# A change to a kernel

A Trainium2 kernel in raw Bass. Each change is traced through the code before it is run; then its result is given, and at the end why.

## The inputs

From the reference program:

~~~python
kernel_name = 'mk_adj_resnorm_d4_adj_r2_585aa7'
~~~

The reference program's inputs, by name, type and shape:

~~~text
x: float32 [128, 128, 128]
adj: float32 [128, 128, 128]
nodemask: float32 [128, 128]
L1_gnn_weight: float32 [5, 128, 128]
L1_gnn_w_ih: float32 [384, 128]
L1_gnn_w_hh: float32 [384, 128]
L1_gnn_b_ih: float32 [384]
L1_gnn_b_hh: float32 [384]
L2_gnn_W: float32 [128, 128]
L2_gnn_b: float32 [128]
L3_gnn_W_rel: float32 [128, 128]
L3_gnn_b_rel: float32 [128]
L3_gnn_W_root: float32 [128, 128]
L3_gnn_ln_gamma: float32 [128]
L3_gnn_ln_beta: float32 [128]
~~~

## The kernel

This version passes the check below. Parts that the changes do not touch are left out, as marked.

~~~python
from contextlib import ExitStack
import concourse.bass as bass
from concourse import mybir
F32 = mybir.dt.float32
F16 = mybir.dt.float16
I32 = mybir.dt.int32
ALU = mybir.AluOpType
ACT = mybir.ActivationFunctionType
AX = mybir.AxisListType
P = 128
C = 4
G = 4
W = C * P
BG = G * C
EPS = 1e-5
TINY_SQ = 1e-30
ATANH_MAX = 1.0 - 1e-7
BALL_MAX = 1.0 - 0.004
SERIES_BELOW = 0.25
SCALE_EXP = 8
PRE_IN, PRE_ART, PRE_XT, PRE_MM, PRE_BALL, PRE_V, PRE_LN, PRE_X1, PRE_X1T = 0, 4, 6, 7, 11, 12, 16, 17, 19
PRE_DINV = 10
POST_V2, POST_LN2, POST_X2, POST_X2T, POST_H, POST_Y = 0, 4, 6, 7, 8, 9
POST_LN3, POST_X3, POST_H3, POST_AGG, POST_CONV, POST_LN4, POST_OUT = 13, 15, 16, 17, 19, 23, 25
ART_STEPS = 22
BALL_STEPS = 5
LN_STEPS = 9
LN3_STEPS = 13
def build(nc, x, adj, nodemask, weight, w_ih, w_hh, b_ih, b_hh, w2, b2, w_rel, b_rel, w_root, gamma, beta, out):
    NB = x.shape[0] // BG
    L = weight.shape[0]
    S = L * G
    SN = S - G
    LOOP0, LOOP1 = 2, NB - 2
    with ExitStack() as ctx:
        def sb(name, shape, dt=F32):
            return ctx.enter_context(nc.sbuf_tensor(name, shape, dt))
        def pb(name, dt=F32):
            return ctx.enter_context(nc.psum_tensor(name, [P, 2048 // mybir.dt.size(dt)], dt))
        def sem(name):
            return ctx.enter_context(nc.semaphore(name))
        def sems(name, n):
            return [sem(f"{name}{i}") for i in range(n)]
        ident = sb("ident", [P, P])
        ident16 = sb("ident16", [P, P], F16)
# ... lines 46 to 54 left out
        down = sb("down", [P, 3])
        bi = sb("bi", [P, 3])
        bh = sb("bh", [P, 3])
        bias_rz = sb("bias_rz", [P, 3])
# ... lines 59 to 94 left out
        n_st = sb("n_st", [P, G, 2, C, P], F16)
        h_st = sb("h_st", [P, G, W])
        hh_st = sb("hh_st", [P, G, W], F16)
        hl_st = sb("hl_st", [P, G, W], F16)
        agg_hi = sb("agg_hi", [P, 2, W], F16)
        agg_lo = sb("agg_lo", [P, 2, W], F16)
        r_s = sb("r_s", [P, 2, W])
        z_s = sb("z_s", [P, 2, W])
        t_s = sb("t_s", [P, 2, W])
        c_s = sb("c_s", [P, 2, W])
        d_s = sb("d_s", [P, 2, W])
# ... lines 106 to 122 left out
        p_hn, p_r, p_in, p_z, p_agg = (pb(f"p_{n}") for n in ("hn", "r", "in", "z", "agg"))
        p_nt = pb("p_nt", F16)
# ... lines 125 to 151 left out
        def ge(eng, s, value):
            if not isinstance(value, int) or value > 0:
                eng.wait_ge(s, value)
        def live(batch):
            return not isinstance(batch, int) or 0 <= batch < NB
        def due(b, t, first, ahead):
            for g in range(G):
                if (first + g) % S == t:
                    batch = b + ahead - (first + g) // S
                    if live(batch):
                        yield batch, g
        def due_batch(b, t, first, ahead):
            batch = b + ahead - first // S
            return [batch] if first % S == t and live(batch) else []
        def earlier(b, t, back):
            batch, slot = (b, t - back) if t >= back else (b - 1, t - back + S)
            return [(batch, slot)] if live(batch) else []
        def following(b, t):
            batch, slot = (b, t + 1) if t < S - 1 else (b + 1, 0)
            return [(batch, slot)] if live(batch) else []
        def run(eng, slot):
            for b in range(-1, LOOP0):
                for t in range(S):
                    slot(b, t)
            with eng.Fori(LOOP0, LOOP1) as b:
                for t in range(S):
                    slot(b, t)
            for b in range(LOOP1, NB + 2):
                for t in range(S):
                    slot(b, t)
        def graphs(row):
            return row[:, :].unsqueeze(1).broadcast_to([P, C, P])
        def columns(small, g):
            return small[:, C * g:C * g + C].unsqueeze(2).broadcast_to([P, C, P])
        def col(small, g, c):
            return small[:, C * g + c:C * g + c + 1]
        RSTD, SHIFT, VAR = 6, 7, 5
        def ln_dve(dve, st, ln, step, steps, batch, st_done):
            me, mo, qe, qo = st[:, :, 1], st[:, :, 4], st[:, :, 2], st[:, :, 5]
            ge(dve, st_done, G * batch + G)
            dve.tensor_tensor(ln[:, 0], me, mo, ALU.add).then_inc(step, 1)
            dve.tensor_tensor(ln[:, 1], me, mo, ALU.subtract).then_inc(step, 1)
            dve.tensor_tensor(ln[:, 2], qe, qo, ALU.add).then_inc(step, 1)
            ge(dve, step, steps * batch + 2)
            dve.tensor_tensor(ln[:, 3], ln[:, 1], ln[:, 1], ALU.mult).then_inc(step, 1)
            ge(dve, step, steps * batch + 4)
            dve.scalar_tensor_tensor(out=ln[:, 4], in0=ln[:, 3], scalar=P / 4.0, in1=ln[:, 2],
                                     op0=ALU.mult, op1=ALU.add).then_inc(step, 1)
            ge(dve, step, steps * batch + 5)
            dve.tensor_scalar(ln[:, VAR], ln[:, 4], 1.0 / P, None, ALU.mult).then_inc(step, 1)
            ge(dve, step, steps * batch + 6)
            dve.tensor_scalar(ln[:, 8], ln[:, VAR], EPS, None, ALU.add).then_inc(step, 1)
        def ln_pool(pool, ln, step, steps, batch, after=7):
            ge(pool, step, steps * batch + after)
            pool.tensor_tensor(ln[:, RSTD], ln[:, 8], half16[:, 1], ALU.pow).then_inc(step, 1)
        def ln_shift(dve, ln, step, steps, batch):
            ge(dve, step, steps * batch + steps - 1)
            dve.scalar_tensor_tensor(out=ln[:, SHIFT], in0=ln[:, 0], scalar=-0.5, in1=ln[:, RSTD],
                                     op0=ALU.mult, op1=ALU.mult).then_inc(step, 1)
        SET_MASK, SET_W2, SET_V = 4, 5, 9
        block = ctx.enter_context(nc.Block())
        @block.sync
        def _(sp):
            def load_x(at, g):
                src = x[bass.ds(at, C), :, :].rearrange("c n d -> n c d")
                sp.dma_start(x_in[:, g], src).then_inc(x_loaded[g], 16)
            def load_adj(at, g):
                src = adj[bass.ds(at, C), :, :].rearrange("c i j -> i c j")
                sp.dma_start(adj_in[:, g], src).then_inc(adj_loaded[g], 16)
# ... lines 221 to 223 left out
            loads = [
                (w_ih_n[:, :, :], w_ih.rearrange("(k p) c -> p k c", p=P)),
                (weight_n[:, :, :], weight.rearrange("l d c -> d l c")),
                (w_hh_n[:, :, :], w_hh.rearrange("(k p) c -> p k c", p=P)),
                (bi[:, :], b_ih.rearrange("(k p) -> p k", p=P)),
                (bh[:, :], b_hh.rearrange("(k p) -> p k", p=P)),
                (mask_n[:, :], nodemask),
# ... lines 231 to 240 left out
            def counts(*values):
                return [v if isinstance(v, int) else sp.compute_val(v) for v in values]
            def slot(b, t):
                for q, g in due(b, t, POST_OUT, -1):
                    at, rows = counts(q * BG + C * g, G * q + g + 1)
                    ge(sp, out_ready, rows)
                    dst = out[bass.ds(at, C), :, :].rearrange("c n d -> n c d")
                    sp.dma_start(dst, v4[:, g]).then_inc(out_stored[g], 16)
                if t == 5 and live(b):
                    at, read = counts(b * BG, G * b)
                    ge(sp, s_set_act, SET_MASK)
                    ge(sp, v2_done, read)
                    sp.dma_start(mask_post[:, :], maskT[:, bass.ds(at, BG)]).then_inc(mask_in, 16)
                    for g in range(G):
                        x1_there, = counts(G * b + g + 1)
                        ge(sp, x1_ready, x1_there)
                        sp.dma_start(x1_post[:, g], x1_pre[:, g]).then_inc(x1_post_in[g], 16)
                if t >= S - G - 1 and t < S - 1 and live(b + 2):
                    g = t - (S - G - 1)
                    at, read = counts((b + 2) * BG + C * g, G * (b + 1) + g + 1)
                    ge(sp, v1_done, read)
                    load_x(at, g)
                if t >= S - G:
                    g = t - (S - G)
                    if live(b + 2):
                        at, read = counts((b + 2) * BG + C * g, G * (b + 1) + g + 1)
                        ge(sp, linked_ready, read)
                        load_adj(at, g)
                    if live(b):
                        read, there = counts(G * (b - 1) + g + 1, 16 * (b + 1))
                        ge(sp, agg3_ps, read)
                        ge(sp, adjT_mid_in[g], there)
                        sp.dma_start(adjT_post[:, g], adjT_mid[:, g]).then_inc(adjT_post_in[g], 16)
                    if live(b + 1):
                        moved, there = counts(16 * (b + 1), G * (b + 1) + g + 1)
                        ge(sp, adjT_post_in[g], moved)
                        ge(sp, adjT_ready, there)
                        sp.dma_start(adjT_mid[:, g], adjT_pre[:, g]).then_inc(adjT_mid_in[g], 16)
# ... lines 279 to 282 left out
        def _(pool):
            pool.memset(ident[:, :], 0.0).then_inc(s_const, 1)
            pool.memset(ident16[:, :], 0.0).then_inc(s_const, 1)
            pool.memset(offdiag[:, :], 1.0).then_inc(s_const, 1)
            pool.memset(half16[:, 0], 0.5).then_inc(s_const, 1)
            pool.memset(half16[:, 1], -0.5).then_inc(s_const, 1)
            pool.wait_ge(s_const, 5)
            for tile, fill in ((ident, 1.0), (ident16, 1.0), (offdiag, 0.0)):
                pool.affine_select(out=tile[:, :], in_=tile[:, :], compare_op=ALU.not_equal, fill=fill, base=0,
                                   pattern=[[-1, P]], channel_multiplier=1).then_inc(s_const, 1)
            pool.wait_ge(s_const, 8)
            def slot(b, t):
                for m, u in earlier(b, t, 1):
                    h_old = h_first if u < G else h_st
                    ge(pool, cand_ready, S * m + u + 1)
                    pool.tensor_tensor(d_s[:, u % 2], h_old[:, u % G], c_s[:, u % 2], ALU.subtract).then_inc(d_ready, 1)
                for q, g in due(b, t, POST_H, -1):
                    ge(pool, dinv_post_done, q + 1)
                    ge(pool, h2b_done, G * q + g + 1)
                    pool.tensor_tensor(h2[:, g % 2], h2[:, g % 2], columns(dinv_post, g), ALU.mult)\
                        .then_inc(h2s_ready, 1)
                for q in due_batch(b, t, POST_LN2 + 1, -1):
                    ln_pool(pool, ln2, ln2_step, LN_STEPS, q)
                for q in due_batch(b, t, POST_LN3 + 1, -1):
                    pool.tensor_tensor(ln3[:, 10], ln3[:, 9], half16[:, 1], ALU.pow).then_inc(ln3_step, 1)
                for q in due_batch(b, t, POST_LN4 + 1, -1):
                    ln_pool(pool, ln4, ln4_step, LN_STEPS, q)
                for p in due_batch(b, t, PRE_LN + 1, 1):
                    ln_pool(pool, ln1, ln1_step, LN_STEPS, p)
                for p in due_batch(b, t, PRE_DINV, 1):
                    ge(pool, degree_done, G * p + G)
                    ge(pool, dinv_mid_done, p)
                    pool.tensor_tensor(dinv_pre[:, :], degree[:, :], half16[:, 1], ALU.pow).then_inc(dinv_pre_done, 1)
                for p, g in due(b, t, PRE_X1 + 1, 1):
                    ge(pool, n_first_hi, G * p + g + 1)
                    pool.tensor_tensor(n_first[:, g, 1], x1_pre[:, g], n_first[:, g, 0], ALU.subtract)\
                        .then_inc(n_first_lo, 1)
                for p, g in due(b, t, PRE_X1T, 1):
                    ge(pool, hh_first_ready, G * p + g + 1)
                    pool.tensor_tensor(hl_first[:, g], h_first[:, g], hh_first[:, g], ALU.subtract)\
                        .then_inc(hl_first_ready, 1)
                for m, u in earlier(b, t, 1):
                    if u < SN:
                        ge(pool, hh_ready, SN * m + u + 1)
                        pool.tensor_tensor(hl_st[:, u % G], h_st[:, u % G], hh_st[:, u % G], ALU.subtract)\
                            .then_inc(hl_ready, 1)
                for p, g in due(b, t, PRE_IN, 1):
                    ge(pool, adj_loaded[g], 16 * (p + 1))
                    ge(pool, degree_done, G * p + g - 1)
                    pool.tensor_tensor(adj_off[:, g % 2], adj_in[:, g], graphs(offdiag), ALU.mult)\
                        .then_inc(adj_off_done, 1)
                for p, g in due(b, t, PRE_XT, 1):
                    ge(pool, art_step, ART_STEPS * (p + 1))
                    ge(pool, sup_ps, G * p + g - 1)
                    pool.tensor_tensor(x_tan[:, g % 2], x_in[:, g], columns(tan_scale, g), ALU.mult)\
                        .then_inc(x_tan_ready, 1)
                for q, g in due(b, t, POST_H3, -1):
                    ge(pool, h3g_done, G * q + g + 1)
                    pool.tensor_tensor(h3[:, g % 2], h3[:, g % 2], graphs(beta_row), ALU.add).then_inc(h3_ready, 1)
                for p in due_batch(b, t, PRE_ART, 1):
                    ge(pool, art_step, ART_STEPS * p + 1)
                    pool.tensor_tensor(art[:, 1], art[:, 0], half16[:, 0], ALU.pow).then_inc(art_step, 1)
                for p in due_batch(b, t, PRE_BALL, 1):
                    ge(pool, ball_step, BALL_STEPS * p + 1)
                    pool.tensor_tensor(ball[:, 1], ball[:, 0], half16[:, 0], ALU.pow).then_inc(ball_step, 1)
                for q in due_batch(b, t, POST_LN3, -1):
                    ln_pool(pool, ln3, ln3_step, LN3_STEPS, q, 10)
            run(pool, slot)
        @block.scalar
        def _(act):
            act.wait_ge(s_set_pe, 1)
            act.activation(w_ihT[:, :, :].rearrange("p k c -> p (k c)"), p_hn[:, 0:3 * P], ACT.Copy).then_inc(s_set_act, 1)
            act.wait_ge(s_set_pe, 2)
            act.activation(weightT[:, 0:W], p_r[:, :], ACT.Copy).then_inc(s_set_act, 1)
            act.wait_ge(s_set_pe, 3)
            act.activation(weightT[:, W:L * P], p_in[:, 0:L * P - W], ACT.Copy).then_inc(s_set_act, 1)
            act.wait_ge(s_set_pe, 4)
            act.activation(maskT[:, :], p_z[:, 0:P], ACT.Copy).then_inc(s_set_act, 1)
            act.wait_ge(s_set_pe, 5)
            act.activation(w2T[:, :], p_z[:, P:2 * P], ACT.Copy).then_inc(s_set_act, 1)
            for k in range(3):
                act.wait_ge(s_set_pe, 6 + k)
                act.activation(vT[:, k, 0:W], (p_hn, p_r, p_in)[k][:, :], ACT.Copy).then_inc(s_set_act, 1)
            act.wait_ge(s_set_pe, 9)
            act.activation(vT[:, :, W:L * P], p_agg[:, 0:3 * P].rearrange("p (k c) -> p k c", k=3), ACT.Copy)\
                .then_inc(s_set_act, 1)
            for l in range(L + 1):
                act.wait_ge(s_set_pe, 10 + l)
                hi = v_hi[:, l] if l < L else u_hi[:, :, :]
                act.activation(hi, (p_a, p_b)[l % 2][:, 0:3 * P].rearrange("p (k c) -> p k c", k=3), ACT.Copy)\
                    .then_inc(s_set_act, 1)
            def apply(dst, src, ln, g, done):
                for c in range(C):
                    last = act.activation(dst[:, g, c], src[:, g, c], ACT.Identity, bias=col(ln[:, SHIFT], g, c),
                                          scale=col(ln[:, RSTD], g, c))
                last.then_inc(done, 1)
            def slot(b, t):
                for m, u in following(b, t):
                    ge(act, agg_ps, S * m + u + 1)
                    act.activation(agg_hi[:, u % 2], p_agg[:, :], ACT.Copy).then_inc(agg_hi_ready, 1)
                for p, g in due(b, t, PRE_X1T, 1):
                    ge(act, x1T_ps, G * p + g + 1)
                    act.activation(h_first[:, g], p_a[:, :], ACT.Copy).then_inc(h_first_ready, 1)
                    act.activation(hh_first[:, g], p_a[:, :], ACT.Copy).then_inc(hh_first_ready, 1)
                for p, g in due(b, t, PRE_MM, 1):
                    ge(act, sup_ps, G * p + g + 1)
                    act.activation(v1[:, g], p_a[:, :].rearrange("p (c d) -> p c d", c=C), ACT.Copy)\
                        .then_inc(sup_ready, 1)
                for p in due_batch(b, t, PRE_BALL + 1, 1):
                    ge(act, ball_step, BALL_STEPS * p + 2)
                    act.activation(ball[:, 2], ball[:, 1], ACT.Tanh).then_inc(ball_step, 1)
                if live(b):
                    ge(act, gates_ps, 4 * (S * b + t) + 2)
                    act.activation(r_s[:, t % 2], p_r[:, :], ACT.Sigmoid, bias=bias_rz[:, 0:1], scale=down[:, 0:1])\
                        .then_inc(r_ready, 1)
                for m, u in earlier(b, t, 1):
                    if u < SN:
                        ge(act, h_done, S * m + u + 1)
                        act.activation(hh_st[:, u % G], h_st[:, u % G], ACT.Copy).then_inc(hh_ready, 1)
                if live(b):
                    ge(act, gates_ps, 4 * (S * b + t) + 4)
                    act.activation(z_s[:, t % 2], p_z[:, :], ACT.Sigmoid, bias=bias_rz[:, 1:2], scale=down[:, 1:2])\
                        .then_inc(z_ready, 1)
                    ge(act, t2_done, S * b + t + 1)
                    act.activation(c_s[:, t % 2], t_s[:, t % 2], ACT.Tanh, bias=bi[:, 2:3], scale=down[:, 2:3])\
                        .then_inc(cand_ready, 1)
                for p in due_batch(b, t, PRE_ART + 1, 1):
                    ge(act, art_step, ART_STEPS * p + 7)
                    act.activation(art[:, 8], art[:, 7], ACT.Ln).then_inc(art_ln_done, 1)
                for q, g in due(b, t, POST_X2, -1):
                    ge(act, ln2_step, LN_STEPS * (q + 1))
                    apply(res, res, ln2, g, x2_ready)
                for q, g in due(b, t, POST_X3, -1):
                    ge(act, ln3_step, LN3_STEPS * (q + 1))
                    apply(res, res, ln3, g, x3_ready)
                for p, g in due(b, t, PRE_X1, 1):
                    ge(act, ln1_step, LN_STEPS * (p + 1))
                    ge(act, x1_post_in[g], 16 * p)
                    apply(x1_pre, v1, ln1, g, x1_ready)
                    ge(act, x1_ready, G * p + g + 1)
                    act.activation(n_first[:, g, 0], x1_pre[:, g], ACT.Copy).then_inc(n_first_hi, 1)
                for p, g in due(b, t, PRE_IN, 1):
                    ge(act, x_loaded[g], 16 * (p + 1))
# ... lines 426 to 438 left out
                for p, g in due(b, t, PRE_IN, 1):
                    ge(act, adjT_ps, G * p + g + 1)
                    ge(act, adjT_mid_in[g], 16 * p)
                    act.activation(adjT_pre[:, g].rearrange("p c i -> p (c i)"), p_a[:, :], ACT.Copy)\
                        .then_inc(adjT_ready, 1)
                for q, g in due(b, t, POST_X2T, -1):
                    ge(act, x2T_ps, G * q + g + 1)
                    ge(act, h2_ps, G * q + g - 1)
                    act.activation(x2T[:, g % 2], p_b[:, :], ACT.Copy).then_inc(x2T_ready, 1)
                for q, g in due(b, t, POST_AGG, -1):
                    ge(act, h3T_ps, G * q + g + 1)
                    ge(act, conv_ps, G * q + g - 1)
                    act.activation(h3T[:, g % 2], p_a[:, :], ACT.Copy).then_inc(h3T_ready, 1)
                    ge(act, agg3_ps, G * q + g + 1)
                    act.activation(agg3[:, g % 2], p_b[:, :], ACT.Copy).then_inc(agg3_ready, 1)
            run(act, slot)
        @block.vector
        def _(dve):
# ... lines 457 to 466 left out
            dve.wait_ge(s_set_dve, 4)
            down_i, up_i = down[:, :].bitcast(I32), up[:, :].bitcast(I32)
            dve.tensor_scalar(down_i, up_i, 0x7F800000, None, ALU.bitwise_and).then_inc(s_set_dve, 1)
            dve.wait_ge(s_set_dve, 5)
            dve.tensor_scalar(up_i, down_i, -1.0, float((254 + SCALE_EXP) << 23), ALU.mult, ALU.add).then_inc(s_set_dve, 1)
            dve.wait_ge(s_set_dve, 6)
            dve.tensor_scalar(down_i, up_i, -1.0, float(254 << 23), ALU.mult, ALU.add).then_inc(s_set_dve, 1)
            for k in range(3):
                dve.tensor_scalar(vT[:, k], vT[:, k], up[:, k:k + 1], None, ALU.mult).then_inc(s_set_dve, 1)
                dve.tensor_scalar(w_hh_n[:, k], w_hh_n[:, k], up[:, k:k + 1], None, ALU.mult).then_inc(s_set_dve, 1)
            dve.wait_ge(s_w[3], 16)
            dve.wait_ge(s_w[4], 16)
            dve.tensor_tensor(bias_rz[:, :], bi[:, :], bh[:, :], ALU.add).then_inc(s_set_dve, 1)
            dve.tensor_tensor(bias_hn[:, :], bh[:, 2:3], up[:, 2:3], ALU.mult).then_inc(s_set_dve, 1)
            for l in range(L + 1):
                dve.wait_ge(s_set_act, 10 + l)
                hi, lo = (v_hi[:, l], v_lo[:, l]) if l < L else (u_hi[:, :, :], u_lo[:, :, :])
                dve.tensor_tensor(lo, (p_a, p_b)[l % 2][:, 0:3 * P].rearrange("p (k c) -> p k c", k=3), hi, ALU.subtract)\
                    .then_inc(s_set_dve, 1)
            def bn(src, g, st, done, src_done, value):
                ge(dve, src_done, value)
                for c in range(C):
                    last = dve.bn_stats(st[:, C * g + c], src[:, g, c])
                last.then_inc(done, 1)
            def art_steps(p):
                k0 = ART_STEPS * p
                def ts(dst, src, wait, a, c_, oa, ob=ALU.bypass):
                    ge(dve, art_step, k0 + wait)
                    dve.tensor_scalar(dst, src, a, c_, oa, ob).then_inc(art_step, 1)
                def tt(dst, i0, i1, wait, op):
                    ge(dve, art_step, k0 + wait)
                    dve.tensor_tensor(dst, i0, i1, op).then_inc(art_step, 1)
                return k0, ts, tt
            def slot(b, t):
                n = S * b + t
                for m, u in earlier(b, t, 1):
                    ge(dve, z_ready, S * m + u + 1)
                    ge(dve, d_ready, S * m + u + 1)
                    dve.tensor_tensor(d_s[:, u % 2], z_s[:, u % 2], d_s[:, u % 2], ALU.mult).then_inc(zd_done, 1)
                    ge(dve, zd_done, S * m + u + 1)
                    if u < G:
                        ge(dve, hT_ps, G * (m - 1) + u + 1)
                    dve.tensor_tensor(h_st[:, u % G], c_s[:, u % 2], d_s[:, u % 2], ALU.add).then_inc(h_done, 1)
                for m, u in following(b, t):
                    ge(dve, agg_hi_ready, S * m + u + 1)
                    dve.tensor_tensor(agg_lo[:, u % 2], p_agg[:, :], agg_hi[:, u % 2], ALU.subtract)\
                        .then_inc(agg_lo_ready, 1)
                for q, g in due(b, t, POST_H, -1):
                    ge(dve, h2_ps, G * q + g + 1)
                    ge(dve, y_ps, G * q + g - 1)
                    dve.tensor_tensor(h2[:, g % 2], p_b[:, :].rearrange("p (c d) -> p c d", c=C), graphs(b2_row), ALU.add)\
                        .then_inc(h2b_done, 1)
                for q, g in due(b, t, POST_CONV, -1):
                    ge(dve, conv_ps, G * q + g + 1)
                    ge(dve, out_stored[g], 16 * q)
                    dve.tensor_tensor(v4[:, g], p_b[:, :].rearrange("p (c d) -> p c d", c=C), graphs(b_rel_row),
                                      ALU.add).then_inc(conv_done, 1)
                for p in due_batch(b, t, PRE_ART + 2, 1):
                    k0, ts, tt = art_steps(p)
                    ge(dve, art_ln_done, p + 1)
                    ge(dve, art_step, k0 + 18)
                    dve.scalar_tensor_tensor(out=art[:, 9], in0=art[:, 8], scalar=0.5, in1=art[:, 6],
                                             op0=ALU.mult, op1=ALU.mult).then_inc(art_step, 1)
                    tt(art[:, 11], art[:, 5], art[:, 9], 19, ALU.subtract)
                    tt(art[:, 11], art[:, 11], art[:, 10], 20, ALU.mult)
                    tt(tan_scale[:, :], art[:, 11], art[:, 9], 21, ALU.add)
                if live(b):
                    ge(dve, r_ready, n + 1)
                    dve.scalar_tensor_tensor(out=t_s[:, t % 2], in0=p_hn[:, :], scalar=bias_hn[:, 0:1],
                                             in1=r_s[:, t % 2], op0=ALU.add, op1=ALU.mult).then_inc(t_done, 1)
                    if 2 <= t < SN + 2:
                        u = t - 2
                        ge(dve, nt_ps, SN * b + u + 1)
                        dve.tensor_copy(n_st[:, u % G].rearrange("p s c d -> p (s c d)"), p_nt[:, :]).then_inc(n_ready, 1)
                    ge(dve, gates_ps, 4 * n + 3)
                    ge(dve, t_done, n + 1)
                    dve.tensor_tensor(t_s[:, t % 2], p_in[:, :], t_s[:, t % 2], ALU.add).then_inc(t2_done, 1)
                for q in due_batch(b, t, POST_LN2 + 1, -1):
                    ln_shift(dve, ln2, ln2_step, LN_STEPS, q)
                for q in due_batch(b, t, POST_LN4 + 1, -1):
                    ln_shift(dve, ln4, ln4_step, LN_STEPS, q)
                for p in due_batch(b, t, PRE_LN + 1, 1):
                    ln_shift(dve, ln1, ln1_step, LN_STEPS, p)
                for q in due_batch(b, t, POST_LN3 + 1, -1):
                    ln_shift(dve, ln3, ln3_step, LN3_STEPS, q)
                for p in due_batch(b, t, PRE_ART + 1, 1):
                    k0, ts, tt = art_steps(p)
                    ts(art[:, 2], art[:, 1], 2, ATANH_MAX, None, ALU.min)
                    ts(art[:, 3], art[:, 2], 3, 1.0, None, ALU.add)
                    ts(art[:, 4], art[:, 2], 4, -1.0, 1.0, ALU.mult, ALU.add)
                    ge(dve, art_step, k0 + 5)
                    dve.reciprocal(art[:, 5], art[:, 4]).then_inc(art_step, 1)
                    tt(art[:, 7], art[:, 3], art[:, 5], 6, ALU.mult)
                    ge(dve, art_step, k0 + 7)
                    dve.reciprocal(art[:, 6], art[:, 1]).then_inc(art_step, 1)
                    tt(art[:, 3], art[:, 2], art[:, 2], 8, ALU.mult)
                    ts(art[:, 4], art[:, 3], 9, 1.0 / 15, None, ALU.mult)
                    for i, k in enumerate((13, 11, 9, 7, 5, 3)):
                        ge(dve, art_step, k0 + 10 + i)
                        dve.scalar_tensor_tensor(out=art[:, 4], in0=art[:, 4], scalar=1.0 / k, in1=art[:, 3],
                                                 op0=ALU.add, op1=ALU.mult).then_inc(art_step, 1)
                    ts(art[:, 5], art[:, 4], 16, 1.0, None, ALU.add)
                    ts(art[:, 10], art[:, 2], 17, SERIES_BELOW, None, ALU.is_lt)
                for p in due_batch(b, t, PRE_BALL + 1, 1):
# ... lines 571 to 574 left out
                    dve.scalar_tensor_tensor(out=ball[:, 3], in0=ball[:, 2], scalar=BALL_MAX, in1=ball[:, 3],
                                             op0=ALU.min, op1=ALU.mult).then_inc(ball_step, 1)
                for p, g in due(b, t, PRE_V, 1):
                    ge(dve, ball_step, BALL_STEPS * (p + 1))
                    for c in range(C):
                        last = dve.scalar_tensor_tensor(out=v1[:, g, c], in0=v1[:, g, c], scalar=col(ball[:, 3], g, c),
                                                        in1=x_in[:, g, c], op0=ALU.mult, op1=ALU.add)
                    last.then_inc(v1_done, 1)
                    bn(v1, g, st1, st1_done, v1_done, G * p + g + 1)
                for q, g in due(b, t, POST_H3, -1):
                    ge(dve, x3_ready, G * q + g + 1)
                    ge(dve, agg3_ps, G * q + g - 1)
                    for c in range(C):
                        last = dve.scalar_tensor_tensor(out=h3[:, g % 2, c], in0=res[:, g, c], scalar=col(ln3[:, 10], g, c),
                                                        in1=gamma_row[:, :], op0=ALU.mult, op1=ALU.mult)
                    last.then_inc(h3g_done, 1)
                for q, g in due(b, t, POST_OUT, -1):
                    ge(dve, ln4_step, LN_STEPS * (q + 1))
                    for c in range(C):
                        last = dve.tensor_scalar(v4[:, g, c], v4[:, g, c], col(ln4[:, RSTD], g, c),
                                                 col(ln4[:, SHIFT], g, c), ALU.mult, ALU.add)
                    last.then_inc(out_ready, 1)
                if t == PRE_ART - 1:
                    if live(b - 1):
                        ge(dve, dinv_mid_done, b)
                        ge(dve, v3_done, G * (b - 1))
                        dve.tensor_copy(dinv_post[:, :], dinv_mid[:, :])\
                            .then_inc(dinv_post_done, 1)
                    if live(b):
                        ge(dve, dinv_pre_done, b + 1)
                        ge(dve, dinv_post_done, b)
# ... lines 606 to 613 left out
                for q in due_batch(b, t, POST_LN3, -1):
# ... lines 615 to 618 left out
                    ge(dve, ln3_step, k0 + 8)
                    dve.tensor_tensor(ln3[:, 9], ln3[:, 9], ln3[:, VAR], ALU.mult).then_inc(ln3_step, 1)
                    ge(dve, ln3_step, k0 + 9)
                    dve.tensor_scalar(ln3[:, 9], ln3[:, 9], EPS, None, ALU.add).then_inc(ln3_step, 1)
                for p in due_batch(b, t, PRE_ART, 1):
                    ge(dve, sumsq_done, G * p + G)
# ... lines 625 to 640 left out
                for q, g in due(b, t, POST_CONV, -1):
                    ge(dve, relu_ready, G * q + g + 1)
                    dve.scalar_tensor_tensor(out=v4[:, g], in0=res[:, g], scalar=2.0, in1=v4[:, g],
                                             op0=ALU.mult, op1=ALU.add).then_inc(v4_done, 1)
                    bn(v4, g, st4, st4_done, v4_done, G * q + g + 1)
                for q, g in due(b, t, POST_Y, -1):
# ... lines 647 to 665 left out
        def _(pe):
            def turn(dst, src, n, identity=ident):
                for k in range(n):
                    last = pe.transpose(dst[:, P * k:P * k + P], src(k), identity[:, :])
                return last
            pe.wait_ge(s_const, 8)
            pe.wait_ge(s_w[0], 16)
            turn(p_hn, lambda k: w_ih_n[:, k], 3).then_inc(s_set_pe, 1)
            pe.wait_ge(s_w[1], 16)
            turn(p_r, lambda k: weight_n[:, k], C).then_inc(s_set_pe, 1)
            turn(p_in, lambda k: weight_n[:, C + k], L - C).then_inc(s_set_pe, 1)
            pe.wait_ge(s_w[5], 16)
            turn(p_z, lambda k: mask_n[:, :], 1).then_inc(s_set_pe, 1)
            pe.wait_ge(s_w[6], 16)
            pe.wait_ge(s_set_act, SET_MASK)
            turn(p_z[:, P:2 * P], lambda k: w2_n[:, :], 1).then_inc(s_set_pe, 1)
            pe.wait_ge(s_set_act, SET_W2)
            for k in range(3):
                pe.matmul((p_hn, p_r, p_in)[k][:, :], w_ihT[:, k], weightT[:, 0:W], start=True, stop=True)\
                    .then_inc(s_set_pe, 1)
            for k in range(3):
                last = pe.matmul(p_agg[:, P * k:P * k + P], w_ihT[:, k], weightT[:, W:L * P], start=True, stop=True)
            last.then_inc(s_set_pe, 1)
            pe.wait_ge(s_set_dve, 13)
            for l in range(L + 1):
                if l >= 2:
                    pe.wait_ge(s_set_dve, 15 + l - 1)
                src = (lambda k: vT[:, k, P * l:P * l + P]) if l < L else (lambda k: w_hh_n[:, k])
                turn((p_a, p_b)[l % 2], src, 3).then_inc(s_set_pe, 1)
            pe.wait_ge(s_set_dve, 15 + L + 1)
            for k in range(8, 13):
# ... lines 697 to 699 left out
            def claim(b, bank):
                if reader[bank]:
                    s, per, off, c = reader[bank]
                    ge(pe, s, per * (b + off) + c)
            def read_by(b, bank, s, batch_off, g):
                reader[bank] = (s, G, batch_off, g + 1)
            def next_iteration():
                for k, v in reader.items():
                    if v:
                        reader[k] = (v[0], v[1], v[2] - 1, v[3])
            def split3(bank, hi, lo, xh, xl, start, stop, before_lo=None):
                pe.matmul(bank[:, :], hi, xh, start=start, stop=False)
                pe.matmul(bank[:, :], lo, xh, start=False, stop=False)
                if before_lo:
                    before_lo()
                return pe.matmul(bank[:, :], hi, xl, start=False, stop=stop)
            def off_of(first, g, ahead):
                return ahead - (first + g) // S
            def aggregate(b, t):
                g = t % G
                n_old = n_first if t < G else n_st
                if t < G:
                    ge(pe, n_first_lo, G * b + g + 1)
                    ge(pe, linked_ready, G * b + g + 1)
                else:
                    ge(pe, n_ready, SN * b + t - G + 1)
                ge(pe, agg_lo_ready, S * b + t)
                for c in range(C):
                    for part in range(2):
                        last = pe.matmul(p_agg[:, P * c:P * c + P], n_old[:, g, part, c], linked[:, g, P * c:P * c + P],
                                         start=(part == 0), stop=(part == 1))
                last.then_inc(agg_ps, 1)
            def slot(b, t):
                g0, l, n = t % G, t // G, S * b + t
                for m, u in following(b, t):
                    aggregate(m, u)
                for p, g in due(b, t, PRE_MM, 1):
                    ge(pe, x_tan_ready, G * p + g + 1)
                    claim(b, "a")
                    for c in range(C):
                        last = pe.matmul(p_a[:, P * c:P * c + P], adjT_pre[:, g, c], x_tan[:, g % 2, c],
                                         start=True, stop=True)
                    last.then_inc(sup_ps, 1)
                    read_by(b, "a", sup_ready, off_of(PRE_MM, g, 1), g)
                for p, g in due(b, t, PRE_X1T, 1):
                    ge(pe, x1_ready, G * p + g + 1)
                    claim(b, "a")
                    turn(p_a, lambda c: x1_pre[:, g, c], C).then_inc(x1T_ps, 1)
                    read_by(b, "a", hh_first_ready, off_of(PRE_X1T, g, 1), g)
                for q, g in due(b, t, POST_CONV, -1):
# ... lines 750 to 754 left out
                        pe.matmul(o, agg3[:, g % 2, P * c:P * c + P], w_rel_s[:, :], start=True, stop=False)
                        last = pe.matmul(o, h3T[:, g % 2, P * c:P * c + P], w_root_s[:, :], start=False, stop=True)
                    last.then_inc(conv_ps, 1)
                    read_by(b, "b", conv_done, off_of(POST_CONV, g, -1), g)
                for q, g in due(b, t, POST_H, -1):
                    ge(pe, x2T_ready, G * q + g + 1)
                    claim(b, "b")
                    for c in range(C):
                        last = pe.matmul(p_b[:, P * c:P * c + P], x2T[:, g % 2, P * c:P * c + P], w2T[:, :],
                                         start=True, stop=True)
                    last.then_inc(h2_ps, 1)
                    read_by(b, "b", h2b_done, off_of(POST_H, g, -1), g)
                if live(b) and 2 <= t < SN + 2:
                    u = t - 2
                    ge(pe, hl_ready, SN * b + u + 1)
                    ge(pe, n_ready, SN * b + u)
                    turn(p_nt, lambda c: hh_st[:, u % G, P * c:P * c + P], C, ident16)
                    turn(p_nt[:, W:2 * W], lambda c: hl_st[:, u % G, P * c:P * c + P], C, ident16).then_inc(nt_ps, 1)
                if live(b):
                    if l == 0:
                        ge(pe, hl_first_ready, G * b + g0 + 1)
                        hh, hl = hh_first[:, g0], hl_first[:, g0]
                    else:
                        ge(pe, hl_ready, SN * b + t - G + 1)
                        hh, hl = hh_st[:, g0], hl_st[:, g0]
                    ah, al = agg_hi[:, t % 2], agg_lo[:, t % 2]
                    ge(pe, t_done, n)
                    split3(p_hn, u_hi[:, 2], u_lo[:, 2], hh, hl, True, True).then_inc(gates_ps, 1)
                    ge(pe, r_ready, n)
                    split3(p_r, u_hi[:, 0], u_lo[:, 0], hh, hl, True, False)
                    ge(pe, agg_hi_ready, n + 1)
                    split3(p_r, v_hi[:, l, 0], v_lo[:, l, 0], ah, al, False, True,
                           lambda: ge(pe, agg_lo_ready, n + 1)).then_inc(gates_ps, 1)
                    ge(pe, t2_done, n)
                    split3(p_in, v_hi[:, l, 2], v_lo[:, l, 2], ah, al, True, True).then_inc(gates_ps, 1)
                    ge(pe, z_ready, n)
                    split3(p_z, u_hi[:, 1], u_lo[:, 1], hh, hl, True, False)
                    split3(p_z, v_hi[:, l, 1], v_lo[:, l, 1], ah, al, False, True).then_inc(gates_ps, 1)
                for p, g in due(b, t, PRE_IN, 1):
                    ge(pe, adj_loaded[g], 16 * (p + 1))
                    claim(b, "a")
                    turn(p_a, lambda c: adj_in[:, g, c], C).then_inc(adjT_ps, 1)
                    read_by(b, "a", adjT_ready, off_of(PRE_IN, g, 1), g)
                for q, g in due(b, t, POST_V2, -1):
                    ge(pe, h_done, S * q + S - G + g + 1)
                    claim(b, "b")
                    turn(p_b, lambda c: h_st[:, g, P * c:P * c + P], C).then_inc(hT_ps, 1)
                    read_by(b, "b", v2_done, off_of(POST_V2, g, -1), g)
                for q, g in due(b, t, POST_X2T, -1):
                    ge(pe, x2_ready, G * q + g + 1)
                    claim(b, "b")
                    turn(p_b, lambda c: res[:, g, c], C).then_inc(x2T_ps, 1)
                    read_by(b, "b", x2T_ready, off_of(POST_X2T, g, -1), g)
                for q, g in due(b, t, POST_Y, -1):
# ... lines 809 to 816 left out
                for q, g in due(b, t, POST_AGG, -1):
                    ge(pe, h3_ready, G * q + g + 1)
                    claim(b, "a")
                    turn(p_a, lambda c: h3[:, g % 2, c], C).then_inc(h3T_ps, 1)
                    read_by(b, "a", h3T_ready, off_of(POST_AGG, g, -1), g)
                    claim(b, "b")
# ... lines 823 to 830 left out
_INS = ['x', 'adj', 'nodemask', 'L1_gnn_weight', 'L1_gnn_w_ih', 'L1_gnn_w_hh', 'L1_gnn_b_ih', 'L1_gnn_b_hh',
        'L2_gnn_W', 'L2_gnn_b', 'L3_gnn_W_rel', 'L3_gnn_b_rel', 'L3_gnn_W_root', 'L3_gnn_ln_gamma', 'L3_gnn_ln_beta']
_OUTS = [((128, 128, 128), 'float32')]
def kernel(**inputs):
# ... lines 835 to 840 left out
    for name in _INS:
        a = _np.ascontiguousarray(inputs[name])
        arrays[f"in_{name}_dram"] = a
        args.append(nc.dram_tensor(f"in_{name}_dram", a.shape, _mybir.dt.from_np(a.dtype), kind="ExternalInput").ap())
    for i, (shape, dtype) in enumerate(_OUTS):
        dt = _mybir.dt.from_np(_np.dtype(dtype))
        args.append(nc.dram_tensor(f"out_{i}_dram", shape, dt, kind="ExternalOutput").ap())
# ... lines 848 to 852 left out
~~~

## The check

Each version is built for the chip and then run in the instruction-level simulator with its race detector on. The run must end, and the outputs must be finite and agree with the reference within bounds. A version can fail by a data race, a semaphore race, a deadlock, NaN or inf, wrong values, a read of memory that it has not written, or a refusal by the build. The simulator fills memory that was never written with NaN and refuses most reads of bytes that still belong to an earlier tile. The race detector takes semaphore waits and drains, with what follows from them, as order. Queue order serves between TensorE's matmuls and transposes, except in the row-tile case below; on another engine it does not order a compute instruction's write after an earlier compute instruction's read, whatever the distance. It also counts as data races, when nothing orders them, two engines on one PSUM bank and 32-partition quadrant, reads included; two matmuls from different row tiles of one tiling mode into one bank and quadrant; and two Pool instructions in which different Q7 cores both read or both write the same 16 partitions, the cores being counted from each operand's start partition. A wait on an engine's compute instruction covers its earlier compute instructions. Most reads of SBUF or PSUM bytes last written under another tensor's name are refused, padding included.

## Change 1, to the kernel above

~~~diff
--- before.py
+++ after.py
@@ -292,6 +292,11 @@
                                    pattern=[[-1, P]], channel_multiplier=1).then_inc(s_const, 1)
             pool.wait_ge(s_const, 8)
             def slot(b, t):
+                for m, u in earlier(b, t, 2):
+                    if u < SN:
+                        ge(pool, hh_ready, SN * m + u + 1)
+                        pool.tensor_tensor(hl_st[:, u % G], h_st[:, u % G], hh_st[:, u % G], ALU.subtract)\
+                            .then_inc(hl_ready, 1)
                 for m, u in earlier(b, t, 1):
                     h_old = h_first if u < G else h_st
                     ge(pool, cand_ready, S * m + u + 1)
@@ -321,11 +326,6 @@
                     ge(pool, hh_first_ready, G * p + g + 1)
                     pool.tensor_tensor(hl_first[:, g], h_first[:, g], hh_first[:, g], ALU.subtract)\
                         .then_inc(hl_first_ready, 1)
-                for m, u in earlier(b, t, 1):
-                    if u < SN:
-                        ge(pool, hh_ready, SN * m + u + 1)
-                        pool.tensor_tensor(hl_st[:, u % G], h_st[:, u % G], hh_st[:, u % G], ALU.subtract)\
-                            .then_inc(hl_ready, 1)
                 for p, g in due(b, t, PRE_IN, 1):
                     ge(pool, adj_loaded[g], 16 * (p + 1))
                     ge(pool, degree_done, G * p + g - 1)
@@ -377,9 +377,6 @@
                                           scale=col(ln[:, RSTD], g, c))
                 last.then_inc(done, 1)
             def slot(b, t):
-                for m, u in following(b, t):
-                    ge(act, agg_ps, S * m + u + 1)
-                    act.activation(agg_hi[:, u % 2], p_agg[:, :], ACT.Copy).then_inc(agg_hi_ready, 1)
                 for p, g in due(b, t, PRE_X1T, 1):
                     ge(act, x1T_ps, G * p + g + 1)
                     act.activation(h_first[:, g], p_a[:, :], ACT.Copy).then_inc(h_first_ready, 1)
@@ -395,10 +392,9 @@
                     ge(act, gates_ps, 4 * (S * b + t) + 2)
                     act.activation(r_s[:, t % 2], p_r[:, :], ACT.Sigmoid, bias=bias_rz[:, 0:1], scale=down[:, 0:1])\
                         .then_inc(r_ready, 1)
-                for m, u in earlier(b, t, 1):
-                    if u < SN:
-                        ge(act, h_done, S * m + u + 1)
-                        act.activation(hh_st[:, u % G], h_st[:, u % G], ACT.Copy).then_inc(hh_ready, 1)
+                for m, u in following(b, t):
+                    ge(act, agg_ps, S * m + u + 1)
+                    act.activation(agg_hi[:, u % 2], p_agg[:, :], ACT.Copy).then_inc(agg_hi_ready, 1)
                 if live(b):
                     ge(act, gates_ps, 4 * (S * b + t) + 4)
                     act.activation(z_s[:, t % 2], p_z[:, :], ACT.Sigmoid, bias=bias_rz[:, 1:2], scale=down[:, 1:2])\
@@ -406,6 +402,10 @@
                     ge(act, t2_done, S * b + t + 1)
                     act.activation(c_s[:, t % 2], t_s[:, t % 2], ACT.Tanh, bias=bi[:, 2:3], scale=down[:, 2:3])\
                         .then_inc(cand_ready, 1)
+                for m, u in earlier(b, t, 1):
+                    if u < SN:
+                        ge(act, h_done, S * m + u + 1)
+                        act.activation(hh_st[:, u % G], h_st[:, u % G], ACT.Copy).then_inc(hh_ready, 1)
                 for p in due_batch(b, t, PRE_ART + 1, 1):
                     ge(act, art_step, ART_STEPS * p + 7)
                     act.activation(art[:, 8], art[:, 7], ACT.Ln).then_inc(art_ln_done, 1)
@@ -499,18 +499,6 @@
                 return k0, ts, tt
             def slot(b, t):
                 n = S * b + t
-                for m, u in earlier(b, t, 1):
-                    ge(dve, z_ready, S * m + u + 1)
-                    ge(dve, d_ready, S * m + u + 1)
-                    dve.tensor_tensor(d_s[:, u % 2], z_s[:, u % 2], d_s[:, u % 2], ALU.mult).then_inc(zd_done, 1)
-                    ge(dve, zd_done, S * m + u + 1)
-                    if u < G:
-                        ge(dve, hT_ps, G * (m - 1) + u + 1)
-                    dve.tensor_tensor(h_st[:, u % G], c_s[:, u % 2], d_s[:, u % 2], ALU.add).then_inc(h_done, 1)
-                for m, u in following(b, t):
-                    ge(dve, agg_hi_ready, S * m + u + 1)
-                    dve.tensor_tensor(agg_lo[:, u % 2], p_agg[:, :], agg_hi[:, u % 2], ALU.subtract)\
-                        .then_inc(agg_lo_ready, 1)
                 for q, g in due(b, t, POST_H, -1):
                     ge(dve, h2_ps, G * q + g + 1)
                     ge(dve, y_ps, G * q + g - 1)
@@ -534,13 +522,26 @@
                     ge(dve, r_ready, n + 1)
                     dve.scalar_tensor_tensor(out=t_s[:, t % 2], in0=p_hn[:, :], scalar=bias_hn[:, 0:1],
                                              in1=r_s[:, t % 2], op0=ALU.add, op1=ALU.mult).then_inc(t_done, 1)
-                    if 2 <= t < SN + 2:
-                        u = t - 2
-                        ge(dve, nt_ps, SN * b + u + 1)
-                        dve.tensor_copy(n_st[:, u % G].rearrange("p s c d -> p (s c d)"), p_nt[:, :]).then_inc(n_ready, 1)
+                for m, u in following(b, t):
+                    ge(dve, agg_hi_ready, S * m + u + 1)
+                    dve.tensor_tensor(agg_lo[:, u % 2], p_agg[:, :], agg_hi[:, u % 2], ALU.subtract)\
+                        .then_inc(agg_lo_ready, 1)
+                if live(b):
                     ge(dve, gates_ps, 4 * n + 3)
                     ge(dve, t_done, n + 1)
                     dve.tensor_tensor(t_s[:, t % 2], p_in[:, :], t_s[:, t % 2], ALU.add).then_inc(t2_done, 1)
+                for m, u in earlier(b, t, 1):
+                    ge(dve, z_ready, S * m + u + 1)
+                    ge(dve, d_ready, S * m + u + 1)
+                    dve.tensor_tensor(d_s[:, u % 2], z_s[:, u % 2], d_s[:, u % 2], ALU.mult).then_inc(zd_done, 1)
+                    ge(dve, zd_done, S * m + u + 1)
+                    if u < G:
+                        ge(dve, hT_ps, G * (m - 1) + u + 1)
+                    dve.tensor_tensor(h_st[:, u % G], c_s[:, u % 2], d_s[:, u % 2], ALU.add).then_inc(h_done, 1)
+                if live(b) and 2 <= t < SN + 2:
+                    u = t - 2
+                    ge(dve, nt_ps, SN * b + u + 1)
+                    dve.tensor_copy(n_st[:, u % G].rearrange("p s c d -> p (s c d)"), p_nt[:, :]).then_inc(n_ready, 1)
                 for q in due_batch(b, t, POST_LN2 + 1, -1):
                     ln_shift(dve, ln2, ln2_step, LN_STEPS, q)
                 for q in due_batch(b, t, POST_LN4 + 1, -1):
@@ -731,8 +732,6 @@
                 last.then_inc(agg_ps, 1)
             def slot(b, t):
                 g0, l, n = t % G, t // G, S * b + t
-                for m, u in following(b, t):
-                    aggregate(m, u)
                 for p, g in due(b, t, PRE_MM, 1):
                     ge(pe, x_tan_ready, G * p + g + 1)
                     claim(b, "a")
@@ -764,12 +763,6 @@
                                          start=True, stop=True)
                     last.then_inc(h2_ps, 1)
                     read_by(b, "b", h2b_done, off_of(POST_H, g, -1), g)
-                if live(b) and 2 <= t < SN + 2:
-                    u = t - 2
-                    ge(pe, hl_ready, SN * b + u + 1)
-                    ge(pe, n_ready, SN * b + u)
-                    turn(p_nt, lambda c: hh_st[:, u % G, P * c:P * c + P], C, ident16)
-                    turn(p_nt[:, W:2 * W], lambda c: hl_st[:, u % G, P * c:P * c + P], C, ident16).then_inc(nt_ps, 1)
                 if live(b):
                     if l == 0:
                         ge(pe, hl_first_ready, G * b + g0 + 1)
@@ -785,11 +778,20 @@
                     ge(pe, agg_hi_ready, n + 1)
                     split3(p_r, v_hi[:, l, 0], v_lo[:, l, 0], ah, al, False, True,
                            lambda: ge(pe, agg_lo_ready, n + 1)).then_inc(gates_ps, 1)
+                for m, u in following(b, t):
+                    aggregate(m, u)
+                if live(b):
                     ge(pe, t2_done, n)
                     split3(p_in, v_hi[:, l, 2], v_lo[:, l, 2], ah, al, True, True).then_inc(gates_ps, 1)
                     ge(pe, z_ready, n)
                     split3(p_z, u_hi[:, 1], u_lo[:, 1], hh, hl, True, False)
                     split3(p_z, v_hi[:, l, 1], v_lo[:, l, 1], ah, al, False, True).then_inc(gates_ps, 1)
+                if live(b) and 2 <= t < SN + 2:
+                    u = t - 2
+                    ge(pe, hl_ready, SN * b + u + 1)
+                    ge(pe, n_ready, SN * b + u)
+                    turn(p_nt, lambda c: hh_st[:, u % G, P * c:P * c + P], C, ident16)
+                    turn(p_nt[:, W:2 * W], lambda c: hl_st[:, u % G, P * c:P * c + P], C, ident16).then_inc(nt_ps, 1)
                 for p, g in due(b, t, PRE_IN, 1):
                     ge(pe, adj_loaded[g], 16 * (p + 1))
                     claim(b, "a")
~~~

### Trace

1. Hunks in order.
 - Pool: the `hl_st` subtraction moves to the top of the slot and from `earlier(b, t, 1)` to `earlier(b, t, 2)` (`hh_ready`, `hl_ready`).
 - ACT: the `agg_hi` copy moves from the top to after `r_s`; the `hh_st` copy moves from before `z_s` to after `c_s`.
 - DVE: the `zd`/`h_st` pair moves from the top to after the `t2_done` add; `agg_lo` moves to between `t_done` and `t2_done`; the `n_st` copy goes after `h_done`.
 - PE: `aggregate` moves to between the `p_r` and `p_in` matmuls; the `p_nt` transposes go after `p_z`.

2. Sizes. `vT[:, :, W:L*P]` is filled from three 128-column parts of `p_agg`, so L=5, S=20, SN=16. Below, n = 20b+t.

3. Is there a wait cycle? Take n=10. PE `aggregate` of 11 needs `n_ready` 8 (u=7). That copy is in DVE slot 9, fed by PE slot 9's transposes, which need `hl_ready` 8. Pool issues that at the top of slot 9 after `hh` of 7 (ACT slot 8), after `h` of 7 (DVE slot 8). Every arrow goes back in slots or forward inside one. At the batch start, `hT_ps` from PE slot 0 precedes `h` of u=0 in DVE slot 1; `hT` for g=3 needs `h` of 19, made in DVE slot 0. No cycle appears. `earlier(b, t, 2)` at t=0,1 gives u=18,19, which `u < SN` drops, so counts still run 1 to 16 per batch.

4. Can `agg_hi[:, u % 2]` be overwritten too soon? The write for n+1 waits for `agg_ps` n+2; that `aggregate` follows `p_z` of n-1 on PE, the last reader of that half. TensorE matmuls complete in program order, as the Trainium skill's TensorE page states. `agg_lo` inherits this through `agg_hi_ready`. PE rewrites `p_agg` only after `ge(pe, agg_lo_ready, S * b + t)`, here called for slot n+1: count n+1 covers `agg_lo` of n, itself after `agg_hi` of n. Bank and buffers are ordered.

5. `c_s` and `d_s`. `c` of n waits `t2_done` n+1; in DVE slot n that follows `h` of n-2 in slot n-1, the last reader of that half. Pool's `d` of n-1 waits `cand_ready` n, hence `t2` of n-1, later than `h` of n-3. Both close.

6. `hh_st` of n-1 overwrites the tile gates n-1 read; `h_done` for n-1 depends on `z_ready`, hence on gate 4(n-1)+4. `hl_st` follows `hh_ready`, so the same holds.

7. `z_s`: ACT `z` of n overwrites the half that DVE's `zd_done` multiply of n-2 reads. That multiply is in DVE slot n-1, now after `t2` of n-1. `z` waits `gates_ps` 4n+4. PE before it waits `t_done` n and `t2_done` n; both increments now come before the multiply. `agg_lo_ready` n+1 also names an add before it. So what closes the pair? For n-2 with u<16, ACT slot n-1 ran `ge(act, h_done, S * m + u + 1)` for `hh_st`, and `h_done` follows the multiply. Closed for those.

8. For u from 16 to 19 the `if u < SN` removes that wait. At t=18 (u=16), `aggregate` of 19 waits `n_ready` 16, whose copy in DVE slot 17 now comes after `h` of 16; PE reaches `p_z` of 18 later. Closed.

9. t=19, b=0: `z` of 19 waits `gates_ps` 80 and writes `z_s[:, 1]`; the multiply of u=17 reads it in DVE slot 18. The PE slot is past the `2 <= t < SN + 2` range, and `aggregate` goes to (1,0), which takes the `t < G` branch: `n_first_lo`, `linked_ready`, `agg_lo_ready` 20. `n_first_lo` comes from Pool after ACT's `n_first_hi`; `agg_lo` of 19 lies before the multiply. PRE_X1T's `x1_ready` rests on `ln1_step`, finished in slot 17. `hl_ready` 16 rests on `h` of 15. POST work is dead at b=0. Nothing printed reaches past `t2_done` 19 on DVE. `linked_ready`'s increment lies in left-out lines; the load schedule asks for linked g=0 already at t=16, so it gives no evidence of covering slot 18.

10. The old order put the multiply of 17 before `t2` of 18, so `t2_done` 19 covered it; the move dropped that cover. t=0 and t=1 (u=18, 19) look alike: PE's `hT` wait in slot 0 reaches only `h` of 16. Engines are independent, so issue order gives nothing here.

11. Weighing: no cycle, and the other moved buffers close. The write of `z_s[:, 1]` at t=19 against the DVE read for u=17 is left unordered, a write after a read across engines. The race detector is expected to report it; the values would probably still be right. The residual doubt is the unseen `linked_ready` line.

Verdict before the run: it fails with a data race (chance of passing: 12 in 100).

### Result

The version failed with a data race.

~~~text
RaceCondition: Single-core race (core 0)
WRITE(z_s) without proper synchronization with prior op READ(z_s) which is DVE instruction #273, but this WRITE is only synchronized with DVE instructions through #272.
Prior Instruction I-4088 : DVE TensorTensor wait:S[d_ready]>=18 out=[dt.float32@d_s_set+512:[[1024, 128], [1, 512]]] in=[dt.float32@z_s_set+512:[[1024, 128], [1, 512]], dt.float32@d_s_set+512:[[1024, 128], [1, 512]]] op=AluOpType.mult  update:S[zd_done]++1
Current Instruction I-1778 : ACT Activation wait:S[gates_ps]>=80 out=[dt.float32@z_s_set+512:[[1024, 128], [1, 512]]] in=[dt.float32@p_z_set:[[512, 128], [1, 512]], dt.float32@bias_rz_set+1:[[3, 128], [1, 1]], dt.float32@down_set+1:[[3, 128], [1, 1]], 0] func=ActivationFunctionType.Sigmoid  update:S[z_ready]++1
~~~

## Trying a fix

Step 9 found it: `d_ready` >= 18 marks the multiply of u=17, `gates_ps` >= 80 the sigmoid of n=19, both on `z_s[:, 1]`; DVE order stops at #272, the read is #273. ACT needs `zd_done` n-1, which also covers t=0 and t=1 from step 10.

~~~diff
--- before.py
+++ after.py
@@ -397,4 +397,5 @@
                     act.activation(agg_hi[:, u % 2], p_agg[:, :], ACT.Copy).then_inc(agg_hi_ready, 1)
                 if live(b):
+                    ge(act, zd_done, S * b + t - 1)
                     ge(act, gates_ps, 4 * (S * b + t) + 4)
                     act.activation(z_s[:, t % 2], p_z[:, :], ACT.Sigmoid, bias=bias_rz[:, 1:2], scale=down[:, 1:2])\
~~~

Count n-1 of `zd_done` includes the multiply of n-2, the last reader of the half of `z_s` that n rewrites. That multiply sits in DVE slot n-1 and needs only `z` and `c_s` from ACT slot n-2, so no cycle arises. The next increment follows DVE's own wait for the same count, so the semaphore stays ordered. For n=0 and 1 `ge` skips the wait. The remaining risk is a hidden race around left-out lines. Chance of passing: 90 in 100.

The patched version passed the check.

The pass confirms that the one `zd_done` wait orders the reported pair and brings no deadlock; the patched version was not run on a chip. It cures the fault and keeps every move: `z` of n may no longer start before the multiply of n-2. The forecast's "needs only `z` and `c_s` from ACT slot n-2" is false: DVE slot n-1 first waits for `r_ready` n and `agg_hi_ready` n+1, from ACT slot n-1.

## Why change 1 failed

The check's rule decides: the write needs order from waits or drains, direct or through other engines, that reaches the earlier read. Before the change, `t_done` also covered it. The Trainium skill's architecture page calls unsynchronised access by independent engines a real hazard: by waits alone, z of 19 may replace z of 17 before DVE reads it. Pool's `d_s` of 17 is ordered, through `n_first_lo` 5; the multiply is not. On a chip: not run.

The trace in hindsight. The verdict was right. Steps 9 and 10 decided it. Step 7 has a false phrase, "names an add before it": the instruction behind `agg_lo_ready` is `ALU.subtract`, and its place before the multiply is correct. Step 9 left `linked_ready` open because its increment is in left-out lines; the message settles that, since order stopped short of the multiply. The t=0 and t=1 cases in step 10 are not reported. Step 11's "values would probably still be right" is a guess that no run tested. The patched version's pass bears out, in the simulator, the absence of a cycle in step 3, since it only adds a wait. It agrees with the closings of steps 4 to 6 but does not test them one by one.

To carry over. When a consumer is moved behind another increment on its engine, recheck every buffer it reads: find which wait, of the next writer or of the work that it waits for, names an instruction at or after the new place, including the trips where a guard such as `if u < SN` removes that wait.
